# A change to a kernel

A Trainium2 kernel in raw Bass for eight cores. Each change is traced through the code before it is run; then its result is given, and at the end why.

## The inputs

From the reference program:

~~~python
kernel_name = 'mk_seq_postln_d1_jaxref_1024_0f7295'
~~~

The reference program's inputs, by name, type and shape, before any split over the cores:

~~~text
L0_attn_x: float32 [8, 4096, 1024]
L0_attn_Wq: float32 [1024, 1024]
L0_attn_bq: float32 [1024]
L0_attn_Wk: float32 [1024, 1024]
L0_attn_bk: float32 [1024]
L0_attn_Wv: float32 [1024, 1024]
L0_attn_bv: float32 [1024]
L0_attn_Wo: float32 [1024, 1024]
L0_attn_bo: float32 [1024]
L0_ffn_router_indices: int32 [2048, 2]
L0_ffn_routing_weights: float32 [2048, 8]
L0_ffn_gate_up_proj: float32 [8, 1024, 2048]
L0_ffn_gate_up_proj_bias: float32 [8, 2048]
L0_ffn_down_proj: float32 [8, 1024, 1024]
L0_ffn_down_proj_bias: float32 [8, 1024]
~~~

## The kernel

This version passes the check below. Parts that the changes do not touch are left out, as marked.

~~~python
import contextlib
import numpy as np
import ml_dtypes
import concourse.bass as bass
import concourse.mybir as mybir
from concourse.bass_utils import run_bass_kernel_spmd
F32 = mybir.dt.float32
BF16 = mybir.dt.bfloat16
I32 = mybir.dt.int32
AF = mybir.ActivationFunctionType
ALU = mybir.AluOpType
AX = mybir.AxisListType
B = 8
SEQ = 4096
D = 1024
NE = 8
NT = 2048
NQ2 = NT // B
EPS = 1e-5
NEG = -1e30
NSLOT = 10
LNEXP_SET = 6
_NC_CACHE = {}
class Unit:
    PARTS = {"K": 4, "Q": 4, "Q2": 2, "V": 2, "B": 4, "O": 4, "G": 2, "D": 2, "S1": 1, "M": 1}
    def __init__(self, kind, a=0, b=0, c=0, d=0):
        self.kind, self.a, self.b, self.c, self.d = kind, a, b, c, d
        self.u = self.i = self.slot = self.slot0 = self.rope = self.bank = -1
        self.prev = None
class Order:
    def __init__(self):
        self.steps = []
        self.slots = []
        self.begin = {}
        self.tend = {}
        self.build()
        self.number()
    def kchunk(self, s, c):
        return 4 * s + c if s < 4 else 16 + 8 * ((s - 4) // 8) + 7 - c
    def last_user(self, n):
        return n // 4 if n < 16 else 4 + n - 16
    def proj(self, n):
        if n < 16:
            out = [Unit("K", n)]
            if n % 4 == 3:
                out.append(Unit("Q2", n // 4))
        else:
            out = [Unit("K", n), Unit("Q", n)]
        return out + [Unit("V", n, 0), Unit("V", n, 1)]
    def s1_side(self, s):
        return [Unit("S1", s, p, qt, c) for p in range(2) for qt in range(2) for c in range(2 * qt + 2)]
    def s1_main(self, s):
        j = 7 - (s - 4) % 8
        return [Unit("S1", s, p, qt, c) for p in range(2) for qt in range(4) for c in range(j + 1)]
    def s1_chunk(self, s, c):
        return [Unit("S1", s, p, qt, c) for p in range(2) for qt in range(4)]
    def build(self):
        def alone(units):
            for x in units:
                self.slots.append((None, [(x, p, Unit.PARTS[x.kind]) for p in range(Unit.PARTS[x.kind])]))
        def block(s, longs, short, nxt=None, own=True, hi=0.97):
            if s < 4:
                kts = list(range(16))
            else:
                j = 7 - (s - 4) % 8
                kts = [4 * c + i for c in range(j - 1, -1, -1) for i in range(4)] + [4 * j + i for i in range(4)]
            n = 4 * len(kts)
            longs = [x for _, x in sorted(longs, key=lambda y: y[0])]
            parts = [(x, p, Unit.PARTS[x.kind]) for x in longs for p in range(Unit.PARTS[x.kind])]
            lo = 0.25 if longs and longs[0].kind == "O" and s > 28 else 0.0
            items = [(lo + (hi - lo) * (i + 0.5) / len(parts), 2, x) for i, x in enumerate(parts)]
            items += [(share, 1, (x, 0, 1)) for share, x in short]
            items.sort(key=lambda y: y[0])
            at = [[] for _ in range(n)]
            total, sofar = sum(c for _, c, _ in items), 0
            for share, c, x in items:
                k = int((n - 1) * (sofar + 0.5 * c) / total)
                at[max(k, min(n - 1, int(share * n)) if lo else 0)].append(x)
                sofar += c
            if own:
                at[3].append((Unit("M", s, 1), 0, 1))
            if nxt is not None:
                last = max([i for i in range(n) for x, _, _ in at[i] if (x.kind, x.a, x.b) == ("S1", nxt, 0)] + [0])
                assert last < n - 4
                at[min(n - 4, last + 3)].append((Unit("M", nxt, 0), 0, 1))
            self.begin[s] = len(self.slots)
            for h in range(4):
                for i, kt in enumerate(kts):
                    self.steps.append((s, h, kt, i == 0, i == len(kts) - 1))
                    self.slots.append((len(self.steps) - 1, at[h * len(kts) + i]))
            self.tend[s] = len(self.steps)
        def even(units, lo, hi):
            return [(lo + (hi - lo) * (i + 0.5) / len(units), x) for i, x in enumerate(units)]
        for n in range(4):
            alone(self.proj(n))
        alone(self.s1_side(0) + [Unit("M", 0, 0), Unit("M", 0, 1)])
        for s in range(4):
            longs, short = [], []
            if s < 3:
                pr = [x for n in range(4 * s + 4, 4 * s + 8) for x in self.proj(n)]
                longs += even(pr + [Unit("B")] if s == 1 else pr, 0, 1)
                short += even(self.s1_side(s + 1), 0.8, 0.95)
            else:
                for n in range(16, 22):
                    f = (n - 16) / 6
                    longs += even(self.proj(n), f, f + 1 / 6)
                    if n > 16:
                        short += even(self.s1_chunk(4, 7 - (n - 17)), f, f + 1 / 6)
            block(s, longs, short, s + 1 if s < 3 else None, s > 0, 0.72 if s < 3 else 0.97)
        alone(self.proj(22))
        alone(self.s1_chunk(4, 2))
        alone(self.proj(23))
        alone(self.s1_chunk(4, 1))
        alone(self.proj(24))
        alone(self.s1_chunk(4, 0) + [Unit("M", 4, 0), Unit("M", 4, 1)])
        pieces = [Unit("G", e, i) if i < 8 else Unit("D", e, i - 8) for e in range(NE) for i in range(12)]
        for m in range(32):
            s, g, j = 4 + m, m // 8, 7 - m % 8
            longs, short = [], []
            if m + 9 < 32:
                longs += even(self.proj(16 + m + 9), 0, 0.9)
            if j > 0:
                short += even(self.s1_main(s + 1), 0, 0.9)
            if g < 3:
                nxt = 4 + 8 * (g + 1)
                if j == 6:
                    short += even(self.s1_chunk(nxt, 7) + self.s1_chunk(nxt, 6), 0.3, 0.95)
                elif 0 < j < 6:
                    short += even(self.s1_chunk(nxt, j), 0.3, 0.95)
                elif j == 0:
                    short += even(self.s1_chunk(nxt, j), 0.1, 0.85)
            if m == 0:
                longs += [(0.25, Unit("O", 3, 0)), (0.3, Unit("O", 3, 1))]
            else:
                longs += even(pieces[:j + 1], 0, 1) if pieces else []
                pieces = pieces[j + 1:]
            if m >= 25:
                longs += even([Unit("O", s - 1, qt) for qt in range(4)], 0.2, 1.0)
            block(s, longs, short, s + 1 if m < 31 else None, m > 0)
        assert not pieces
        self.begin[36] = len(self.slots)
        for _ in range(8):
            self.slots.append((None, []))
        for qt in range(4):
            alone([Unit("O", 35, qt)])
            for _ in range(3):
                self.slots.append((None, []))
        for _ in range(6):
            self.slots.append((None, []))
    def ahead(self, k, n):
        t = self.slots[k][0]
        while n > 0 and self.slot_of.get(t + 1) == k + 1:
            t, k, n = t + 1, k + 1, n - 1
        return t
    def number(self):
        self.units = []
        count = {}
        self.find = {}
        self.rope_at, self.late = {}, {}
        ropes = 0
        self.done = [[] for _ in self.slots]
        held, last, flip = [None, None], [None, None], 0
        for k, (_, parts) in enumerate(self.slots):
            for x, p, n in parts:
                if p == 0:
                    x.bank = 1 - flip if held[1 - flip] is None else flip
                    assert held[x.bank] is None
                    x.slot0, x.prev, flip = k, last[x.bank], x.bank
                    held[x.bank] = last[x.bank] = x
                if p == n - 1:
                    held[x.bank] = None
                    x.u, x.slot = len(self.units), k
                    x.i = count.get(x.kind, 0)
                    count[x.kind] = x.i + 1
                    self.units.append(x)
                    self.done[k].append(x)
                    self.find[(x.kind, x.a, x.b, x.c, x.d)] = x
                    if x.kind in ("K", "Q", "Q2"):
                        x.rope, ropes = ropes, ropes + 1
        self.slot_of = {t: k for k, (t, _) in enumerate(self.slots) if t is not None}
        self.ropes = [x for x in self.units if x.rope >= 0]
        self.maxdone = {}
        for x in self.units:
            if x.kind == "S1":
                self.maxdone[(x.a, x.b)] = x
        self.max_order = sorted(self.maxdone, key=lambda y: self.maxdone[y].u)
        self.max_count = {y: i + 1 for i, y in enumerate(self.max_order)}
def qbuf(s):
    return 3 if s >= 4 and (s - 4) % 8 == 0 else s % 3
def qturn(s):
    if qbuf(s) == 3:
        return (s - 4) // 8
    return sum(1 for x in range(s) if qbuf(x) == qbuf(s))
def mbuf(s):
    return 2 if s >= 4 and (s - 4) % 8 == 0 else s % 2
INPUTS = {
    "xT": ([8, 128, 4096], F32), "x": ([SEQ, D], F32),
    "x0T": ([4, 128, 4096], F32), "xqT": ([128, 2048], F32), "xq": ([NQ2, D], F32),
    "wk": ([4, 128, 2048], F32), "wq": ([4, 128, 2048], F32), "wv": ([4, 128, 2048], F32),
    "wo": ([128, 8192], F32),
    "bk": ([128, 8], F32), "bq": ([128, 8], F32), "bv": ([128, 8], F32), "bo": ([1, D], F32),
    "gu": ([NE, 8, 128, 2048], F32), "dn": ([NE, 4, 128, 2048], F32),
    "bgu": ([128, 128], F32), "dnb": ([NE, D], F32),
    "ridx": ([128, 4], I32), "rw": ([128, 16], F32),
    "tab": ([4, 8, 128, 1536], BF16), "tabq": ([4, 128, 768], BF16),
    "maskd": ([128, 128], BF16), "masks": ([128, 1024], BF16),
    "trineg": ([128, 128], BF16), "sideneg": ([128, 16], BF16), "ident": ([128, 128], BF16),
    "iota8": ([128, 8], F32), "epsc": ([128, 3], F32), "zrow": ([144, 512], BF16),
}
def build_program():
    od = Order()
    nc = bass.Bass("TRN2", target_bir_lowering=False)
    es = contextlib.ExitStack()
    io = {n: nc.dram_tensor(n, shape, dt, kind="ExternalInput").ap() for n, (shape, dt) in INPUTS.items()}
    out_d = nc.dram_tensor("out", [SEQ, D], F32, kind="ExternalOutput").ap()
    outf_d = nc.dram_tensor("out_ffn", [NQ2, D], F32, kind="ExternalOutput").ap()
    def dram(name, shape, dt):
        return nc.dram_tensor(name, shape, dt, kind="Internal").ap()
    xbf_d = dram("xbf_d", [12, 128, 4096], BF16)
    q_d = dram("q_d", [36, 4, 65, 512], BF16)
    ctx_d = dram("ctx_d", [8, 8, 128, 512], BF16)
    ctxs_d = dram("ctxs_d", [8, 128, 256], BF16)
    h1_d = dram("h1_d", [NQ2, D], BF16)
    def sb(name, shape, dt):
        return es.enter_context(nc.sbuf_tensor(name, shape, dt))
    def sem(name):
        return es.enter_context(nc.semaphore(name))
    KP = sb("KP", [128, NSLOT * 4 * 512], BF16)
    VP = sb("VP", [128, NSLOT * 4 * 384], BF16)
    QP = sb("QP", [128, 4 * 4 * 512], BF16)
    XT = [sb(f"XT{i}", [128, 4096], BF16) for i in range(2)]
    WK = [sb(f"WK{i}", [128, 2048], BF16) for i in range(2)]
    WQ = [sb(f"WQ{i}", [128, 2048], BF16) for i in range(2)]
    WV = [sb(f"WV{i}", [128, 2048], BF16) for i in range(2)]
    TAB = [sb(f"TAB{i}", [128, 1536], BF16) for i in range(2)]
    TABQ = sb("TABQ", [128, 768], BF16)
    P = [sb(f"P{i}", [128, 512], BF16) for i in range(3)]
    EO = sb("EO", [128, 1024], BF16)
    T = sb("T", [128, 1024], BF16)
    ST = [sb(f"ST{i}", [128, 1024], BF16) for i in range(2)]
    CT = [sb(f"CT{i}", [128, 512], BF16) for i in range(2)]
    CXB = sb("CXB", [128, 512], F32)
    REC = sb("REC", [128, 512], F32)
    FW = sb("FW", [128, 8192], BF16)
    BIASB = sb("BIASB", [128, 1024], F32)
    XN = [sb(f"XN{i}", [128, 1024], F32) for i in range(3)]
    HB = sb("HB", [128, 4096], BF16)
    ACC = sb("ACC", [128, 2048], F32)
    FT = sb("FT", [128, 1024], BF16)
    SG = sb("SG", [128, 256], F32)
    MASKD = sb("MASKD", [128, 128], BF16)
    TRINEG = sb("TRINEG", [128, 128], BF16)
    SIDENEG = sb("SIDENEG", [128, 16], BF16)
    IDENT = sb("IDENT", [128, 128], BF16)
    MX = sb("MX", [128, 3 * 128], F32)
    MZ = sb("MZ", [128, 2 * 8 * 65], BF16)
    BKQ = sb("BKQ", [128, 16], F32)
    BGU = sb("BGU", [128, 128], F32)
    BV = sb("BV", [128, 8], F32)
    RIDX = sb("RIDX", [128, 4], I32)
    RW = sb("RW", [128, 16], F32)
    IOTA = sb("IOTA", [128, 8], F32)
    COEF = sb("COEF", [128, 64], F32)
    STAT = sb("STAT", [128, 100], F32)
    EPSC = sb("EPSC", [128, 3], F32)
    XQ, H1T = HB[:, 0:2048], HB[:, 0:2048]
    BVB, INTT, CXS = HB[:, 2048:3072], HB[:, 2048:4096], HB[:, 2048:4096]
    MASKS = FT[:, :]
    G1, U1, GL = FT[:, 0:256], FT[:, 256:512], FT[:, 512:768]
    WO = FW[:, :].rearrange("p (k c) -> p k c", k=8)
    S2 = [es.enter_context(nc.psum_tensor(f"S2_{i}", [128, 512], F32)) for i in range(3)]
    CTX = es.enter_context(nc.psum_tensor("CTX", [128, 512], F32))
    AUX = [es.enter_context(nc.psum_tensor(f"AUX{i}", [128, 1024], F32)) for i in range(2)]
    kp = KP[:, :].rearrange("p (s h c) -> p s h c", s=NSLOT, h=4)
    vp = VP[:, :].rearrange("p (s k c) -> p s k c", s=NSLOT, k=4)
    qp = QP[:, :].rearrange("p (b h c) -> p b h c", b=4, h=4)
    mx = MX[:, :].rearrange("p (b h q c) -> p b h q c", b=3, h=4, q=4)
    mz = MZ[:, :].rearrange("p (b h q z) -> p b h q z", b=2, h=2, q=4)
    mrow = mz[:, :, :, :, 64]
    VO = (0, 64, 192, 256)
    s_c, s_mk, s_bo = sem("consts"), sem("masks_side"), sem("bo_ld")
    s_zr = sem("zero_rows")
    s_xc = [sem(f"xcast{i}") for i in range(12)]
    s_xq = sem("xq_t")
    s_wk = [sem(f"wk{i}") for i in range(2)]
    s_wq = [sem(f"wq{i}") for i in range(2)]
    s_wv = [sem(f"wv{i}") for i in range(2)]
    s_wo = sem("wo_ld")
    s_xs = [sem(f"xt_first{i}") for i in range(2)]
    s_xt = [sem(f"xt{i}") for i in range(2)]
    s_tab = [sem(f"tab{i}") for i in range(2)]
    s_tabq = sem("tabq_ld")
    s_kp = [sem(f"kp{i}") for i in range(NSLOT)]
    s_qst = [sem(f"qst{i}") for i in range(4)]
    s_qp = [sem(f"qp{i}") for i in range(4)]
    s_cs = [[sem(f"cs{i}_{p}") for p in range(2)] for i in range(2)]
    s_cx = sem("cx_ld")
    s_xn = [sem(f"xn{i}") for i in range(3)]
    s_os = [sem(f"os{i}") for i in range(3)]
    s_fw = [sem(f"fw{i}") for i in range(4)]
    s_h1d, s_h1t = sem("h1_st"), sem("h1_t")
    s_dnb = [sem(f"dnb{i}") for i in range(2)]
    s_of = sem("of_st")
    s_u, s_s2, s_pv = sem("unit"), sem("scores"), sem("ctx")
    s_one, s_bvb, s_bias = sem("ones"), sem("bvb"), sem("biasb")
    s_rope, s_mx, s_m = sem("rope"), sem("rowmax_part"), sem("rowmax")
    s_cp, s_rec, s_norm = sem("ctx_copy"), sem("recip"), sem("norm")
    s_zero, s_qz = sem("zero_strips"), sem("zero_rows_q")
    s_oh, s_ln, s_lr = sem("resid"), sem("ln"), sem("ln_scale")
# ... lines 310 to 318 left out
    def wi_of(n):
        return n // 4 if n < 16 else 4 + (n - 16) // 8
    def last_unit_of_w(wi):
        return od.find[("V", 4 * wi + 3 if wi < 4 else 16 + 8 * (wi - 4) + 7, 1, 0, 0)]
    def sname(n):
        return 4 + n - 16
    def pe_bank(e, x):
        y = x.prev
        if y is None:
            return
        if y.kind == "S1":
            e.wait_ge(s_mx, y.i + 1)
        elif y.kind in ("K", "Q", "Q2"):
# ... lines 332 to 344 left out
    def pe_x(e, n):
        if n < 2:
            e.wait_ge(s_xs[n], 16)
        else:
            e.wait_ge(s_xt[n % 2], 16 * (n // 2))
    def s1_cols(x):
        return 128 * (x.c + 1) if x.a >= 4 and x.d == 7 - (x.a - 4) % 8 else 512
    def pe_maxima(e, x):
        s, p, qt, c = x.a, x.b, x.c, x.d
# ... lines 354 to 359 left out
        masked = c >= 2 * qt if s < 4 else c == 7 - (s - 4) % 8
        if s < 4 and x.i == 0:
            e.wait_ge(s_mk, 16)
        for hh in range(2):
            h = 2 * p + hh
            i = e.matmul(aux[:, 512 * hh:512 * hh + cols],
                         qp[:, qbuf(s), h, 128 * qt:128 * (qt + 1)], kp[:, n % NSLOT, h, 0:cols],
                         start=True, stop=not masked)
            if masked and s < 4:
                i = e.matmul(aux[:, 512 * hh:512 * (hh + 1)], IDENT[:, :],
                             MASKS[:, 512 * (c - 2 * qt):512 * (c - 2 * qt + 1)], start=False, stop=True)
            elif masked:
                i = e.matmul(aux[:, 512 * hh + cols - 128:512 * hh + cols], IDENT[:, :], MASKD[:, :],
                             start=False, stop=True)
        i.then_inc(s_u, 1)
    def pe_turn(e, x):
        s, p = x.a, x.b
        e.wait_ge(s_m, od.max_count[(s, p)])
        e.wait_ge(s_zero, 1)
        for hh in range(2):
            for qt in range(2 if s < 4 else 4):
                i = e.matmul(AUX[x.bank][0:65, 512 * hh + 128 * qt:512 * hh + 128 * (qt + 1)],
                             mz[:, od.max_count[(s, p)] % 2, hh, qt, :], IDENT[:, :], start=True, stop=True)
        i.then_inc(s_u, 1)
    def pe_waits(e, x):
# ... lines 385 to 387 left out
        elif x.kind in ("K", "Q", "V"):
# ... lines 389 to 392 left out
        elif x.kind == "B":
            e.wait_ge(s_bvb, 1)
            e.wait_ge(s_wo, 16)
        elif x.kind == "O" and x.a < 4:
            e.wait_ge(s_cx, 16)
            e.wait_ge(s_wo, 16)
# ... lines 399 to 405 left out
        else:
            pc = 12 * x.a + 8 + x.b
            e.wait_ge(s_fw[pc % 4], 16 * (pc // 4 + 1))
            e.wait_ge(s_int, 8 * (x.a + 1))
    def pe_unit(e, x, part, parts):
        aux = AUX[x.bank]
        if part == 0:
# ... lines 413 to 421 left out
        for half in range(2):
            for k in range(8):
                if (8 * half + k) * parts // 16 != part:
                    continue
                if x.kind in ("K", "Q", "Q2"):
# ... lines 427 to 450 left out
                else:
                    pc = 12 * x.a + 8 + x.b
                    w = FW[:, 2048 * (pc % 4):2048 * (pc % 4 + 1)]
                    i = e.matmul(aux[:, 512 * half:512 * half + 256],
                                 INTT[:, 256 * k + 128 * half:256 * k + 128 * (half + 1)],
                                 w[:, 256 * k:256 * (k + 1)], start=(k == 0), stop=(k == 7))
        if part == parts - 1:
            i.then_inc(s_u, 1)
    def span(s, kt):
        if s < 4:
            return 16 * kt, 256
        return max(0, 128 * (kt - 4 * (7 - (s - 4) % 8))), 512
    def pe_scores(e, t):
# ... lines 464 to 473 left out
        i = e.matmul(S2[t % 3][:, c0:nq], kp[:, n % NSLOT, h, 128 * (kt % 4):128 * (kt % 4 + 1)],
                     qp[:, b, h, c0:nq], start=True, stop=not diag)
        if diag and s < 4:
            i = e.matmul(S2[t % 3][:, c0:c0 + 16], IDENT[:, :], SIDENEG[:, :], start=False, stop=True)
        elif diag:
            i = e.matmul(S2[t % 3][:, c0:c0 + 128], IDENT[:, :], TRINEG[:, :], start=False, stop=True)
        i.then_inc(s_s2, 1)
    def pe_ctx(e, t):
        s, h, kt, first, last = od.steps[t]
        n = od.kchunk(s, kt // 4)
        c0, nq = span(s, kt)
        b = 4 * s + h
        if first and b >= 1:
            e.wait_ge(s_cp, b)
        e.wait_ge(s_va, 2 * (2 * n + kt % 4 // 2) + 2)
        e.wait_ge(s_exp, t + 1)
        e.matmul(CTX[:, c0:nq], vp[:, n % NSLOT, kt % 4, VO[h]:VO[h] + 128],
                 P[t % 3][:, c0:nq], start=first, stop=last).then_inc(s_pv, 1)
    def tensor_program(e):
        e.wait_ge(s_c, 16 * 12)
        ahead = 0
        for k, (t, parts) in enumerate(od.slots):
            if t is not None:
                while ahead <= od.ahead(k, 2):
                    pe_scores(e, ahead)
                    ahead += 1
            for x, part, n in parts:
                pe_unit(e, x, part, n)
            if t is not None:
                pe_ctx(e, t)
    LAG = 2
    rope_at, tail_at, dev_at, scale_at, out_at = {}, {}, {}, {}, {}
    for x in od.units:
        if x.rope >= 0:
            rope_at.setdefault(x.slot + LAG, []).append(x)
        if x.kind == "G":
            tail_at.setdefault(x.slot + 4, []).append(x)
        if x.kind == "O":
            dev_at.setdefault(x.slot + 1, []).append(x)
            scale_at.setdefault(x.slot + 2, []).append(x)
            out_at.setdefault(x.slot + 3, []).append(x)
    norm_at, copy_at = {}, {}
    for k, (t, _) in enumerate(od.slots):
        if t is not None and od.steps[t][4]:
            copy_at[k + 1] = t
            norm_at[k + 4] = [t]
# ... lines 520 to 575 left out
    def dve_copy(e, t):
        s, h, kt, first, last = od.steps[t]
        b = 4 * s + h
        nq = 256 if s < 4 else 512
        e.wait_ge(s_pv, t + 1)
        if b >= 1:
            e.wait_ge(s_norm, b)
        e.tensor_copy(CXB[:, 0:nq], CTX[:, 0:nq]).then_inc(s_cp, 1)
    def dve_norm(e, t):
        s, h, kt, first, last = od.steps[t]
        b = 4 * s + h
        nq = 256 if s < 4 else 512
        lo, hi = (0, 64) if h % 2 == 0 else (64, 128)
        ct = CT[b // 2 % 2]
        if b >= 4:
# ... lines 591 to 593 left out
        e.wait_ge(s_rec, b + 1)
        e.tensor_tensor(ct[lo:hi, 0:nq], CXB[lo:hi, 0:nq], REC[lo:hi, 0:nq],
                        ALU.mult).then_inc(s_norm, 1)
    def dve_glu(e, x):
        aux = AUX[x.bank]
        e.wait_ge(s_u, x.u + 1)
        col = 16 * x.a + x.b
        if x.i > 0:
            e.wait_ge(s_int, x.i)
        e.tensor_scalar(G1, aux[:, 0:256], BGU[:, col:col + 1], 7.0, ALU.add, ALU.min).then_inc(s_gu, 1)
        e.tensor_scalar(U1, aux[:, 512:768], BGU[:, col + 8:col + 9], 7.0, ALU.add, ALU.min).then_inc(s_gu, 1)
        e.wait_ge(s_gu, 3 * x.i + 2)
        e.tensor_scalar(U1, U1, -7.0, None, ALU.max).then_inc(s_gu, 1)
    def dve_glu_tail(e, x):
        e.wait_ge(s_sg, 2 * x.i + 2)
        e.tensor_tensor(GL, SG[:, :], G1, ALU.mult).then_inc(s_gl, 1)
        e.wait_ge(s_gl, x.i + 1)
        if x.b == 0 and x.a > 0:
            e.wait_ge(s_u, od.find[("D", x.a - 1, 3, 0, 0)].u + 1)
        e.scalar_tensor_tensor(INTT[:, 256 * x.b:256 * (x.b + 1)], U1, 1.0, GL,
                               ALU.add, ALU.mult).then_inc(s_int, 1)
    def dve_down(e, x):
        aux = AUX[x.bank]
        e.wait_ge(s_u, x.u + 1)
        if x.i == 0:
            e.wait_ge(s_dm, 16)
            e.wait_ge(s_cf, 5)
        elif x.i >= 4:
            e.wait_ge(s_da, 2 * x.i - 6)
        for u in range(2):
            a = ACC[:, 1024 * u + 256 * x.b:1024 * u + 256 * (x.b + 1)]
            e.scalar_tensor_tensor(a, aux[:, 512 * u:512 * u + 256], COEF[:, 16 + 8 * u + x.a:17 + 8 * u + x.a],
                                   a, ALU.mult, ALU.add).then_inc(s_da, 1)
    def dve_rows(e, src, st, chain, n):
        e.bn_stats(st[:, 0:6], src[:, 0:512]).then_inc(chain, 1)
        e.bn_stats(st[:, 6:12], src[:, 512:1024]).then_inc(chain, 1)
        e.wait_ge(chain, n + 2)
        e.bn_aggr(st[:, 12:14], st[:, 0:12].rearrange("p (a b) -> p a b", b=6)).then_inc(chain, 1)
    def la0(o):
        return 2 * o if o < 2 else 4 + 5 * (o - 2)
    def lr0(o):
        return o if o < 2 else 2 + 2 * (o - 2)
    def dve_out(e, x):
        o = x.i
        xn = XN[o % 3]
        e.wait_ge(s_u, x.u + 1)
        e.wait_ge(s_xb, o + 1)
        e.tensor_tensor(xn[:, :], AUX[x.bank][:, :], xn[:, :], ALU.add).then_inc(s_oh, 1)
        e.wait_ge(s_oh, o + 1)
        if o >= 3:
            e.wait_ge(s_on, o - 2)
        dve_rows(e, xn, STAT[:, 20 * (o % 3):20 * (o % 3) + 20], s_ln, 3 * o)
    def dve_scale(e, x):
        o = x.i
        st = STAT[:, 20 * (o % 3):20 * (o % 3) + 20]
        e.wait_ge(s_la, la0(o + 1))
        if o >= 2:
            e.tensor_tensor(st[:, 14:15], st[:, 14:15], st[:, 18:19], ALU.mult).then_inc(s_lr, 1)
            e.wait_ge(s_lr, lr0(o) + 1)
        e.scalar_tensor_tensor(st[:, 15:16], st[:, 12:13], -1.0, st[:, 14:15],
                               ALU.mult, ALU.mult).then_inc(s_lr, 1)
    def dve_coef(e):
# ... lines 656 to 658 left out
        for u in range(2):
            c = COEF[:, 16 + 8 * u:24 + 8 * u]
            e.tensor_scalar(COEF[:, 8 * u:8 * u + 8], IOTA[:, :], COEF[:, 48 + 2 * u:49 + 2 * u], None,
                            ALU.is_equal)
            e.tensor_scalar(c, IOTA[:, :], COEF[:, 49 + 2 * u:50 + 2 * u], None, ALU.is_equal).then_inc(s_cf, 1)
        e.wait_ge(s_cf, 3)
        e.tensor_tensor(COEF[:, 0:16], COEF[:, 0:16], COEF[:, 16:32], ALU.add).then_inc(s_cf, 1)
        e.wait_ge(s_cf, 4)
        e.tensor_tensor(COEF[:, 16:32], COEF[:, 0:16], RW[:, :], ALU.mult).then_inc(s_cf, 1)
    def vector_program(e):
# ... lines 669 to 673 left out
        e.tensor_copy(BVB.rearrange("p (k c) -> p k c", k=8),
                      BV[:, :].unsqueeze(2).to_broadcast([128, 8, 128])).then_inc(s_bvb, 1)
        for k, units in enumerate(od.done):
            if k in copy_at:
                dve_copy(e, copy_at[k])
# ... lines 679 to 738 left out
    def act_recip(e, t, part):
        s, h = od.steps[t][0:2]
        b = 4 * s + h
        nq = 256 if s < 4 else 512
        lo, hi = (0, 64) if h % 2 == 0 else (64, 128)
        sl, sh = (64, 128) if h % 2 == 0 else (0, 64)
        if part == 0:
            e.wait_ge(s_cp, b + 1)
            if b >= 2:
                e.wait_ge(s_norm, b - 1)
            e.activation(REC[lo:hi, 0:nq], CXB[sl:sh, 0:nq], AF.Ln).then_inc(s_lse, 1)
        else:
            e.wait_ge(s_lse, b + 1)
            e.activation(REC[lo:hi, 0:nq], REC[lo:hi, 0:nq], AF.Exp, scale=-1.0).then_inc(s_rec, 1)
    def act_exp(e, t):
        s, h, kt, first, last = od.steps[t]
        c0, nq = span(s, kt)
        e.wait_ge(s_s2, t + 1)
        if t >= 3:
            e.wait_ge(s_pv, t - 2)
        e.activation(P[t % 3][:, c0:nq], S2[t % 3][:, c0:nq], AF.Exp, scale=0.125).then_inc(s_exp, 1)
# ... lines 760 to 774 left out
    def act_out(e, x):
        o = x.i
        st = STAT[:, 20 * (o % 3):20 * (o % 3) + 20]
        e.wait_ge(s_lr, lr0(o + 1))
        if o < 2:
            dst = ACC[:, 1024 * o:1024 * (o + 1)]
        else:
            dst = XN[o % 3][:, :]
        e.activation(dst, XN[o % 3][:, :], AF.Identity, bias=st[:, 15:16], scale=st[:, 14:15]).then_inc(s_on, 1)
    def scalar_program(e):
# ... lines 785 to 788 left out
        for x in od.units:
            if x.kind == "G":
                for i in range(3):
                    glu.setdefault(x.slot + 1 + i, []).append((i, x))
        ahead = 0
        for k, units in enumerate(od.done):
            if od.slots[k][0] is not None:
                while ahead <= od.ahead(k, 1):
                    act_exp(e, ahead)
                    ahead += 1
# ... lines 799 to 834 left out
    def xn_slot(x):
        return x.slot - 12 if x.i < 5 else max(x.slot - 12, outs[x.i - 3].slot + 5)
    def pool_weights(e, wi):
        g = wi % 4
        if wi >= 2:
            e.wait_ge(s_u, last_unit_of_w(wi - 2).u + 1)
        e.dma_start(WK[wi % 2][:, :], io["wk"][g]).then_inc(s_wk[wi % 2], 16)
        e.dma_start(WQ[wi % 2][:, :], io["wq"][g]).then_inc(s_wq[wi % 2], 16)
        e.dma_start(WV[wi % 2][:, :], io["wv"][g]).then_inc(s_wv[wi % 2], 16)
    def pool_bias(e, x):
        o = x.i
        e.wait_ge(s_xn[o % 3], 16 * (o // 3 + 1))
        if o == 0:
            e.wait_ge(s_bias, 1)
        e.tensor_tensor(XN[o % 3][:, :], XN[o % 3][:, :], BIASB[:, :], ALU.add).then_inc(s_xb, 1)
    def pool_piece(e, pc):
        ex, i = pc // 12, pc % 12
        if pc >= 4:
            q = pc - 4
            y = od.find[("G", q // 12, q % 12, 0, 0)] if q % 12 < 8 else od.find[("D", q // 12, q % 12 - 8, 0, 0)]
            e.wait_ge(s_u, y.u + 1)
        else:
            e.wait_ge(s_u, od.find[("O", 3, 1, 0, 0)].u + 1)
        src = io["gu"][ex, i] if i < 8 else io["dn"][ex, i - 8]
        e.dma_start(FW[:, 2048 * (pc % 4):2048 * (pc % 4 + 1)], src).then_inc(s_fw[pc % 4], 16)
    def pool_program(e):
        def xcast(i):
            e.dma_start(xbf_d[i], io["x0T"][i] if i < 4 else io["xT"][11 - i]).then_inc(s_xc[i], 16)
# ... lines 863 to 876 left out
        for i in range(8):
            todo.setdefault(24 * i + od.begin[0], []).append(("x", i))
        for wi in range(2, 8):
            todo.setdefault(last_unit_of_w(wi - 2).slot + 1, []).append(("w", wi))
        for x in od.units:
            if x.kind == "O":
                todo.setdefault(max(0, x.slot - 6, xn_slot(x)), []).append(("bias", x))
        side = od.find[("O", 3, 1, 0, 0)].slot
        todo.setdefault(side + 6, []).append(("h1", 0))
        for pc in range(96):
            q = pc - 4
            if q < 0:
                at = side + 7
            else:
                at = (od.find[("G", q // 12, q % 12, 0, 0)] if q % 12 < 8 else
                      od.find[("D", q // 12, q % 12 - 8, 0, 0)]).slot + 1
            todo.setdefault(at, []).append(("piece", pc))
        todo.setdefault(last_d.slot + 1, []).append(("wo", 0))
        for k in range(len(od.slots)):
            for what, x in todo.get(k, ()):
                if what == "x":
# ... lines 898 to 908 left out
                else:
# ... lines 910 to 915 left out
                    for ex in range(NE):
                        row = XN[ex % 2]
                        e.wait_ge(s_dnb[ex % 2], 16 * (ex // 2 + 1))
                        for u in range(2):
                            a = ACC[:, 1024 * u:1024 * (u + 1)]
                            if ex + u > 0:
                                e.wait_ge(s_dm, 2 * ex + u)
                            e.tensor_scalar(XN[2][:, :], row[:, :], COEF[:, 16 + 8 * u + ex:17 + 8 * u + ex], None,
                                            ALU.mult).then_inc(s_dt, 1)
                            e.wait_ge(s_dt, 2 * ex + u + 1)
                            e.tensor_tensor(a, XN[2][:, :], a, ALU.add).then_inc(s_dm, 1)
    def sp_x(e, n):
        ci = n % 4 if n < 16 else 4 + (n - 16) % 8
        g = wi_of(n) % 4
        pos = n % 4 if n < 16 else 7 - (n - 16) % 8
        if n >= 2:
            e.wait_ge(s_xc[ci], 16)
            e.wait_ge(s_u, od.find[("V", n - 2, 1, 0, 0)].u + 1)
            e.dma_start(XT[n % 2][:, :], xbf_d[ci]).then_inc(s_xt[n % 2], 16)
        if n >= 2:
            y = od.find[("K", n - 2, 0, 0, 0)] if n - 2 < 16 else od.find[("Q", n - 2, 0, 0, 0)]
            e.wait_ge(s_rope, 4 * y.rope + 3)
        e.dma_start(TAB[n % 2][:, :], io["tab"][g, pos]).then_inc(s_tab[n % 2], 16)
    def sp_rope(e, x):
        r = x.rope
        st = ST[r % 2]
        if x.kind == "K":
# ... lines 943 to 946 left out
            else:
                e.wait_ge(s_one, 1)
            for pr in range(2):
                for hh in range(2):
                    e.dma_start(kp[0:64, n % NSLOT, 2 * pr + hh, :],
                                st[64 * hh:64 * (hh + 1), 512 * pr:512 * (pr + 1)]).then_inc(s_kp[n % NSLOT], 16)
        else:
            s, nq = (x.a, 256) if x.kind == "Q2" else (sname(x.a), 512)
            e.wait_ge(s_rope, 4 * r + 4)
            for pr in range(2):
                for hh in range(2):
                    e.dma_start(q_d[s, 2 * pr + hh, 0:64, 0:nq],
                                st[64 * hh:64 * (hh + 1), nq * pr:nq * (pr + 1)]).then_inc(s_qst[s % 4], 16)
    def sp_q(e, s):
        b = qbuf(s)
        nq = 256 if s < 4 else 512
        e.wait_ge(s_qst[s % 4], 64 * (s // 4 + 1))
        e.wait_ge(s_zr, 16)
        e.wait_ge(s_qz, 1)
        old = [y for y in range(s) if qbuf(y) == b]
        if old:
            e.wait_ge(s_pv, od.tend[old[-1]])
        e.dma_start(qp[0:65, b, :, 0:nq], q_d[s, :, :, 0:nq].rearrange("h p c -> p h c")).then_inc(s_qp[b], 16)
    def sp_ctx(e, t):
        s, h, kt, first, last = od.steps[t]
        b = 4 * s + h
        g = s if s < 4 else (s - 4) // 8
        kk = g + 4 * (h // 2)
        e.wait_ge(s_norm, b + 1)
        if s < 4:
            dst = ctxs_d[kk]
        else:
            dst = ctx_d[7 - (s - 4) % 8, kk]
        nq = 256 if s < 4 else 512
        e.dma_start(dst, CT[b // 2 % 2][:, 0:nq]).then_inc(s_cs[s % 2][h // 2], 16)
    def sync_program(e):
# ... lines 983 to 995 left out
        def at(k, what, x):
            todo.setdefault(max(0, k), []).append((what, x))
        for n in range(1, 48):
            at(0 if n < 2 else od.find[("V", n - 2, 1, 0, 0)].slot + 3, "x", n)
        for x in od.ropes:
            at(x.slot + LAG + 1, "rope", x)
            if x.kind == "Q2":
                at(x.slot + LAG + 2, "q", x.a)
                if x.a < 3:
                    at(x.slot + LAG + 1, "tabq", x.a + 1)
            elif x.kind == "Q" and x.a == 16:
                at(x.slot + LAG + 3, "q", 4)
            elif x.kind == "Q" and x.a == 17:
                at(x.slot + LAG + 3, "q", 5)
        for s in range(6, 36):
            if qbuf(s) == 3:
                at(od.begin[s - 7] + 1, "q", s)
            else:
                at(od.begin[s - 1] + 1, "q", s)
        for k, (t, _) in enumerate(od.slots):
            if t is not None and od.steps[t][4] and od.steps[t][1] % 2 == 1:
                at(k + 5, "ctx", t)
        for x in od.units:
            if x.kind == "O":
                at(xn_slot(x), "xn", x)
                if x.a < 4 and x.b == 0:
                    at(x.slot0 - 12, "cxs", x)
                elif x.b == 0:
# ... lines 1024 to 1030 left out
        at(ffn_slot + 4, "of", 0)
        for k in range(len(od.slots) + 12):
            for what, x in todo.get(k, ()):
                if what == "x":
# ... lines 1035 to 1075 left out
                elif what == "h1t":
                    e.wait_ge(s_h1d, 32)
                    e.wait_ge(s_u, od.find[("Q2", 3, 0, 0, 0)].u + 1)
                    for i in range(8):
                        e.dma_start(H1T[:, 256 * i:256 * (i + 1)], h1_d[:, 128 * i:128 * (i + 1)],
                                    transpose=True).then_inc(s_h1t, 16)
                elif what == "dnb":
                    if x >= 2:
# ... lines 1084 to 1092 left out
        for i in range(3):
            e.wait_ge(s_os[i], 16 * len([o for o in range(2, 34) if o % 3 == i]))
        e.wait_ge(s_of, 32)
    with nc.Block() as blk:
        @blk.tensor
        def _(e):
            tensor_program(e)
        @blk.vector
        def _(e):
            vector_program(e)
        @blk.scalar
        def _(e):
            scalar_program(e)
        @blk.gpsimd
        def _(e):
            pool_program(e)
        @blk.sync
        def _(e):
            sync_program(e)
    nc._es = es
    return nc
def host_constants(c):
# ... lines 1115 to 1117 left out
    def tables(pos):
        ang = freq[:, None] * pos[None, :]
        cs, sn = np.cos(ang).astype(np.float32), np.sin(ang).astype(np.float32)
        return cs, sn
# ... lines 1122 to 1127 left out
    r = np.arange(128)
    maskd = np.where(r[None, :] <= r[:, None], 0.0, NEG)
    masks = np.where(np.arange(1024)[None, :] <= 8 * r[:, None] + c, 0.0, NEG)
    trineg = np.where(r[:, None] <= r[None, :], 0.0, NEG)
    sideneg = np.where(r[:, None] <= 8 * np.arange(16)[None, :] + c, 0.0, NEG)
    return {
        "tab": tab, "tabq": tabq, "maskd": maskd.astype(bf), "masks": masks.astype(bf),
        "trineg": trineg.astype(bf), "sideneg": sideneg.astype(bf), "ident": np.eye(128).astype(bf),
        "epsc": np.tile(np.array([EPS, 1.0 + EPS, 1.0], np.float32), (128, 1)),
        "iota8": np.tile(np.arange(8, dtype=np.float32), (128, 1)), "zrow": np.zeros((144, 512), bf),
    }
def chunks_t(x):
    n = x.shape[0] // 512
    return np.ascontiguousarray(x.reshape(n, 512, 8, 128).transpose(0, 3, 2, 1)).reshape(n, 128, 4096)
def by_group(w):
    n = w.shape[1] // 4
    return np.ascontiguousarray(w.reshape(8, 128, 4, n).transpose(2, 1, 0, 3)).reshape(4, 128, 8 * n)
def prep_inputs(L0_attn_x, L0_attn_Wq, L0_attn_bq, L0_attn_Wk, L0_attn_bk,
# ... lines 1146 to 1158 left out
    def rot_cols(w):
        ev, odd = w[:, 0::2].reshape(D, 4, 128), w[:, 1::2].reshape(D, 4, 128)
        return by_group(np.concatenate([ev, odd], axis=2).reshape(D, 1024))
    def rot_bias(b):
        return con(np.stack([b[0::2].reshape(4, 128), b[1::2].reshape(4, 128)], axis=1).reshape(8, 128).T)
# ... lines 1164 to 1169 left out
    shared = {
        "x0T": chunks_t(x[0, :NT]),
        "wk": rot_cols(Wk), "wq": rot_cols(Wq), "wv": by_group(wv),
        "wo": con(Wo.reshape(8, 128, D).transpose(1, 0, 2)).reshape(128, 8192),
        "bk": rot_bias(bk), "bq": rot_bias(bq), "bv": con(bv.reshape(8, 128).T), "bo": con(bo[None, :]),
        "gu": con(gu).reshape(NE, 8, 128, 2048), "dn": con(dn).reshape(NE, 4, 128, 2048),
        "bgu": con(bgu.reshape(128, 128).T), "dnb": con(dnpb),
    }
    maps = []
    for c in range(B):
# ... lines 1180 to 1186 left out
        m["rw"] = con(rw[c::B].reshape(2, 128, NE).transpose(1, 0, 2)).reshape(128, 16)
        maps.append(m)
    return maps
def kernel(**inputs):
    maps = prep_inputs(**inputs)
    if "prog" not in _NC_CACHE:
        _NC_CACHE["prog"] = build_program()
    res = run_bass_kernel_spmd(_NC_CACHE["prog"], maps, core_ids=list(range(B)))
    out = np.stack([np.asarray(r["out"]) for r in res.results], axis=0).astype(np.float32)
    for c in range(B):
        out[0, c:NT:B] = np.asarray(res.results[c]["out_ffn"])
    return out
~~~

## The check

Each version is built for the chip and then run in the instruction-level simulator with its race detector on. The run must end, and the outputs must be finite and agree with the reference within bounds. A version can fail by a data race, a semaphore race, a deadlock, NaN or inf, wrong values, a read of memory that it has not written, or a refusal by the build. The simulator fills memory that was never written with NaN and refuses most reads of bytes that still belong to an earlier tile.

## Change 1, to the kernel above

~~~diff
--- before.py
+++ after.py
@@ -58,19 +58,27 @@
         def alone(units):
             for x in units:
                 self.slots.append((None, [(x, p, Unit.PARTS[x.kind]) for p in range(Unit.PARTS[x.kind])]))
-        def block(s, longs, short, nxt=None, own=True, hi=0.97):
+        def block(s, longs, short, nxt=None, own=True):
             if s < 4:
                 kts = list(range(16))
             else:
                 j = 7 - (s - 4) % 8
                 kts = [4 * c + i for c in range(j - 1, -1, -1) for i in range(4)] + [4 * j + i for i in range(4)]
             n = 4 * len(kts)
-            longs = [x for _, x in sorted(longs, key=lambda y: y[0])]
-            parts = [(x, p, Unit.PARTS[x.kind]) for x in longs for p in range(Unit.PARTS[x.kind])]
-            lo = 0.25 if longs and longs[0].kind == "O" and s > 28 else 0.0
-            items = [(lo + (hi - lo) * (i + 0.5) / len(parts), 2, x) for i, x in enumerate(parts)]
-            items += [(share, 1, (x, 0, 1)) for share, x in short]
-            items.sort(key=lambda y: y[0])
+            longs, short = sorted(longs, key=lambda y: y[0]), sorted(short, key=lambda y: y[0])
+            lo = longs[0][0] if longs and longs[0][1].kind == "O" and s > 28 else 0.0
+            items = []
+            while longs or short:
+                if longs and (not short or longs[0][0] <= short[0][0]):
+                    share, x = longs.pop(0)
+                    parts = Unit.PARTS[x.kind]
+                    for p in range(parts):
+                        items.append((share, 2, (x, p, parts)))
+                        if p < parts - 1 and short and short[0][0] < share + 0.15:
+                            items.append((share, 1, (short.pop(0)[1], 0, 1)))
+                else:
+                    share, x = short.pop(0)
+                    items.append((share, 1, (x, 0, 1)))
             at = [[] for _ in range(n)]
             total, sofar = sum(c for _, c, _ in items), 0
             for share, c, x in items:
@@ -98,7 +106,7 @@
             longs, short = [], []
             if s < 3:
                 pr = [x for n in range(4 * s + 4, 4 * s + 8) for x in self.proj(n)]
-                longs += even(pr + [Unit("B")] if s == 1 else pr, 0, 1)
+                longs += even(pr + [Unit("B")] if s == 1 else pr, 0, 0.72)
                 short += even(self.s1_side(s + 1), 0.8, 0.95)
             else:
                 for n in range(16, 22):
@@ -106,7 +114,7 @@
                     longs += even(self.proj(n), f, f + 1 / 6)
                     if n > 16:
                         short += even(self.s1_chunk(4, 7 - (n - 17)), f, f + 1 / 6)
-            block(s, longs, short, s + 1 if s < 3 else None, s > 0, 0.72 if s < 3 else 0.97)
+            block(s, longs, short, s + 1 if s < 3 else None, s > 0)
         alone(self.proj(22))
         alone(self.s1_chunk(4, 2))
         alone(self.proj(23))
~~~

### Trace

**Step 1, the hunks.**
- Hunk 1: `block` loses `hi`. The merge of `longs` and `short` is rewritten. Long parts all carry their unit's `share`, and one short may be popped after each part but the last, when `short[0][0] < share + 0.15`. `lo` becomes `longs[0][0]`. It touches `at`, and so the PE order, AUX banks, `u` numbers, and every slot-keyed list of DVE, ACT, Pool and SP.
- Hunk 2: for `s < 3` the longs get shares in 0..0.72.
- Hunk 3: the call drops the `hi` argument. No buffer, shape or semaphore changes.

**Step 2, AUX banks under the new order.** Can three units want two banks? Longs are emitted one whole unit at a time; shorts and "M" have one part. So at most one long is held while a single-part unit takes the other bank, and `assert held[x.bank] is None` holds. `x.prev` is recomputed from the order, and `pe_bank` waits by `y.i + 1` or the like (partly left out). Numbering follows completion order, so counts follow the new order.

**Step 3, is `at` filled in order?** When a long is popped its share is at most `short[0][0]`, so every remaining short has at least that share. Item shares never fall, and `max(k, ...)` is monotone. Parts of one unit stay in order.

**Step 4, side blocks s = 0, 1, 2.** For s = 0 there are 13 longs: K,V,V three times, then K,Q2,V,V. Q2 has share 10.5/13·0.72 = 0.58; the last V has 0.692. The 12 shorts start at 0.80625. Q2 + 0.15 = 0.73, so none enters Q2. The last V reaches 0.842, so one S1 goes between its two parts. Cost total is 68 + 12 = 80 over n = 64. Q2's last part is at int(63·59/80) = 46; that S1 is at int(63·66.5/80) = 52. The q load is keyed at 46 + 2 + 2 = 50. For s = 1, B is last with share 0.694 and takes three shorts, also after Q2. These blocks keep S1 behind its Q2 and K.

**Step 5, block s = 3.** Here the shares are windows:
`longs += even(self.proj(n), f, f + 1 / 6)` for n = 16..21, and from n = 17 `short += even(self.s1_chunk(4, 7 - (n - 17)), f, f + 1 / 6)`.
- proj(16) is K, Q, V, V with shares (i + 0.5)/24: 0.0208, 0.0625, 0.1042, 0.1458.
- The first shorts are chunk 7 for n = 17: 0.16667 + (i + 0.5)/48, so 0.17708, 0.19792, 0.21875 and on.

Running the loop by hand: K16 pops first, limit 0.0208 + 0.15 = 0.1708, below 0.17708, so none is inserted. Q16 pops next, limit 0.2125. After part 0 the test `0.17708 < 0.2125` is true and S1(4, p 0, qt 0, c 7) is emitted. After part 1, 0.19792 passes and S1(4, 0, 1, 7) is emitted. After part 2, 0.21875 fails. Part 3 follows.

Cost total is 6·12·2 + 5·8 = 184 and n = 64. Slots: Q16 part 0 at int(63·9/184) = 3, first S1 at int(63·10.5/184) = 3, part 1 at 4, second S1 at 4, parts 2 and 3 at 5. So the PE is to execute S1(4,...) before Q16 is finished.

**Step 6, what does that S1 read?** `pe_maxima` multiplies `qp[:, qbuf(s), h, 128 * qt:128 * (qt + 1)]` with s = 4; `qbuf(4)` is 3. Who writes `qp` buffer 3 first? `qbuf` gives 3 only for s = 4, 12, 20, 28, so its first load is `sp_q(e, 4)`. That waits for `e.wait_ge(s_qst[s % 4], 64 * (s // 4 + 1))`: `s_qst[0]` ≥ 128. Q2 for s = 0 gives 64 (four stores of 16). The other 64 come from the unit whose `sname(x.a)` is 4, and `sname(16)` = 4 + 16 − 16 = 4. That unit is Q16. The list agrees: `elif x.kind == "Q" and x.a == 16: at(x.slot + LAG + 3, "q", 4)`.

Q16's stores stand behind `e.wait_ge(s_rope, 4 * r + 4)`, so behind DVE's rope of Q16, keyed at `x.slot + LAG`. The rope consumes the whole projection, whose `i.then_inc(s_u, 1)` is issued only `if part == parts - 1`, after part 3.

The cycle: S1(4,0,0,7) on PE needs `qp` buffer 3; buffer 3 needs Q16's stores; these need Q16's rope; that needs Q16 part 3, which stands after S1 in the same PE program. The Trainium skill says of the tensor engine that matmuls start and complete in program order, with only weight loads pulled ahead, and a semaphore wait in the stream holds what follows. Nothing lets part 3 overtake.

**Step 7, is the wait really there?** The opening of `pe_maxima` (lines 354 to 359) is left out, so the `s_qp[3]` wait is not seen. `s_qp` is incremented in `sp_q`, and S1 is the first reader of this buffer. With a wait there, the PE stops for ever. Without one, the matmul would read bytes of QP never written. The first version passes with DMA-loaded QP under a race detector, which requires that wait.

**Step 8, the earlier order.** With spread shares 0.97·(i + 0.5)/72, the first short at 0.17708 came after 13 parts, past all 12 parts of proj(16). Q16 was complete there, so the cycle is new.

**Step 9, K in the same block.** S1 chunk 7 uses `kchunk(4, 7)` = 16, whose K16 ends at int(63·7/184) = 2. Its rope is keyed at slot 4 and its KP stores at 5, while S1 is in slot 3. DVE walks `od.done` in slot order, so it would probably meet S1's maximum first, a second cycle; the order within a slot is left out.

**Step 10, the remaining places.** In blocks m ≥ 0 shorts use K projected before the block and q loaded at the block's begin or earlier. For m = 7, S1(12, 0) ends at slot 5 of 16 and M lands at 8, so `last < n - 4` holds. For m = 31, `lo` = 0.3 and O units land in slots 4, 8, 11, 14, with ctx stores keyed at 4. XN turns fit, the third earlier O being 10 or more slots back. m = 29 puts its first O at 8. No fault is seen there, and the builder's assertions are met.

**Step 11, weighing.** The fault of steps 5 and 6 is certain on every schedule, since it is a cycle through one in-order PE stream, and it comes early, in block 3. The alternative, a read of unwritten QP, needs a missing wait that the passing version must have. The forecast is that the program builds and then stalls with PE waiting on `s_qp[3]`.

Verdict before the run: it deadlocks (chance of passing: 3 in 100).

### Result

The version deadlocked.

~~~text
DeadlockException: Deadlock detected!
simulate(): machine quiescent with 5 timeline(s) still parked — deadlock:
  Core 0: DVE waits for PE, PE waits for SP, SP waits for DVE.
  Core 0: DVE is stuck at I-31335 (EventSemaphore, just before kernel.py:536): unit (Sem169) is 109 and must be >= 110. PE I-2886 (Matmult, kernel.py:380) would add 1, but comes 6 instructions after I-2880, where PE is stuck; 1473 more instructions would add to it.
  Core 0: PE is stuck at I-2880 (EventSemaphore, just before kernel.py:373): qp3 (Sem148) is 0 and must be >= 16. SP I-47276 (DMACopy, kernel.py:977) would add 16, but comes 14 instructions after I-47262, where SP is stuck; 3 more instructions would add to it.
  Core 0: SP is stuck at I-47262 (EventSemaphore, just before kernel.py:959): rope (Sem175) is 80 and must be >= 84. DVE I-31343 (TensorTensor, kernel.py:577) would add 1, but comes 8 instructions after I-31335, where DVE is stuck; 255 more instructions would add to it.
  Core 0: PL is stuck at I-46662 (EventSemaphore, just before kernel.py:849): unit (Sem169) is 109 and must be >= 189. PE I-2886 (Matmult, kernel.py:380) would add 1, but comes 6 instructions after I-2880, where PE is stuck; 1473 more instructions would add to it.
  Core 0: ACT is stuck at I-37403 (EventSemaphore, just before kernel.py:724): unit (Sem169) is 109 and must be >= 111. PE I-2886 (Matmult, kernel.py:380) would add 1, but comes 6 instructions after I-2880, where PE is stuck; 1473 more instructions would add to it.
~~~

## Trying a fix

Steps 5, 6 and 9: PE's `qp3` wait for 16 precedes S1(4, 0, 0, 7), which is `unit` 110; DVE awaits that before K16's rope, SP's `rope` 84 (4·20 + 4). Chunk shares in block 3 must clear proj(16) by more than the 0.15 look-ahead.

~~~diff
--- before.py
+++ after.py
@@ -114,5 +114,5 @@
                     longs += even(self.proj(n), f, f + 1 / 6)
                     if n > 16:
-                        short += even(self.s1_chunk(4, 7 - (n - 17)), f, f + 1 / 6)
+                        short += even(self.s1_chunk(4, 7 - (n - 17)), f + 1 / 8, f + 7 / 24)
             block(s, longs, short, s + 1 if s < 3 else None, s > 0)
         alone(self.proj(22))
~~~

The first short has share 0.302; the last V of proj(16) reaches only 0.296. S1 therefore enters after K17's part 0, at int(63·26.5/184) = 9, the slot of the passing order, behind Q16's rope at 7. Later chunks keep their K well ahead, and placement with `lo` = 0 tolerates shares above 1. The remaining risk is a hidden fault in later blocks, whose new order has not yet run, or in left-out waits. Chance of passing: 77 in 100.

The patched version passed the check.

The run shows that the shifted shares pass; slot 9 for block 3's first short is computed from the code, and the run prints no slots. The patch was not run on a chip. The patch cures the fault and keeps the look-ahead in every block; it gives up the shorts inside proj(16) and moves the shares of all of block 3's chunk shorts later by 1/8. "must clear proj(16)" claims more than was tested: a short inside its last V would land in slot 7, level with Q16's rope, whose order against the maxima is left out. No other printed place shows the slip.

## Why change 1 failed

What decides the case is that both in-order programs are keyed to serve the consumer before the producer's next step. The rule for PE comes from `pe_unit`, which signals only after a unit's last part; the rule for DVE comes from `rope_at`, keyed at `x.slot + LAG`. Before the change, evenly spread shares kept block 3's shorts behind the whole of proj(16).

The code's order decides the case. A chip would hang too: the Trainium skill has matmuls in program order and VectorE strict FIFO (not run).

The trace in hindsight. The forecast was right. Steps 5 and 6 decided it. The reported cycle joins links of both: PE stands at the `qp3` wait of steps 6 and 7, not at a wait for K16, while DVE stands at S1's maximum before K16's rope, as step 9 guessed, and SP stands at K16's stores, before Q16's. Q16's part 3 behind S1 on PE is a further link that the message does not name. Both come from the same insertion, and the patched version has neither.

Step 10 is false in "m=29 puts its first O at 8": there n = 48 and the share is 0.3, so it lands at 14.

Step 7 inferred the `s_qp[3]` wait from left-out lines and step 9 guessed DVE's order; the message confirms both.

To carry over. When a change of issue order lets a consumer into the middle of a multi-part producer, check that the consumer does not depend on that producer's last part, or on a step that another in-order engine is keyed to do only after serving the consumer.
